# A change to a kernel

A Trainium2 kernel in raw Bass. Each change is traced through the code before it is run; then its result is given, and at the end why.

## The inputs

From the reference program:

~~~python
kernel_name = 'mk_perceiver_d1_seqx_r2_4c6a2c'
~~~

The reference program's inputs, by name, type and shape:

~~~text
x: float32 [2, 512, 512]
ctx_768: float32 [2, 8192, 384]
mask_BxS2_bf1: bool [2, 8192]
L0_xattn_Wq: float32 [512, 512]
L0_xattn_Wk: float32 [384, 512]
L0_xattn_Wv: float32 [384, 512]
L0_xattn_Wo: float32 [512, 512]
L0_attn_Wq_amp: float32 [512, 512]
L0_attn_Wk_amp: float32 [512, 512]
L0_attn_Wq_phi: float32 [512, 512]
L0_attn_Wk_phi: float32 [512, 512]
L0_attn_Wv: float32 [512, 512]
L0_attn_Wo: float32 [512, 512]
L0_attn_score_log_scale: float32 [16]
L0_ffn_w_router: float32 [512, 16]
L0_ffn_w_fc: float32 [16, 512, 256]
L0_ffn_w_gate: float32 [16, 512, 256]
L0_ffn_w_proj: float32 [16, 256, 512]
~~~

## The kernel

This version passes the check below. Parts that the changes do not touch are left out, as marked.

~~~python
from contextlib import ExitStack
import concourse.bass as bass
from concourse import mybir
ALU = mybir.AluOpType
ACT = mybir.ActivationFunctionType
F32 = mybir.dt.float32
F16 = mybir.dt.float16
BF16 = mybir.dt.bfloat16
U32 = mybir.dt.uint32
U8 = mybir.dt.uint8
I32 = mybir.dt.int32
AX = mybir.AxisListType
PI = 3.141592653589793
WS = 64.0
CS = 16.0
# ... lines 16 to 25 stand in the diff
        self.n = 0
    def up(self):
        self.n += 1
        return self.n
class Stage:
    def __init__(self, base, turns, adds):
        self.base, self.turns, self.adds = dict(base), turns, adds
    def at(self, name, i, k=0):
        n = self.adds.get(name, 0)
        return i * n + (self.base[name] + k) if n and self.turns > 1 else self.base[name] + k
# ... lines 36 to 38 left out
def general_stages():
    stages, base = [], dict.fromkeys(GENERAL, 1)
    attend = dict(pe=192, dve=144, act=68, d0=16, d1=16, d2=16, d3=16, d4=16)
# ... lines 42 to 52 stand in the diff
    w = sb("f_w", [128, 4, 512], F32, m1)
    xn = sb("f_xn", [128, 8, 512], F32, m1)
    xT = sb("f_xT", [128, 4, 1024], F32, m1)
# ... lines 56 to 59 left out
    wk = sb("f_wk", [128, 3, 512], F32, m2)
    wv = sb("f_wv", [128, 3, 512], F32, m2)
# ... lines 62 to 65 left out
    m8 = sb("f_m8", [128, 8192], U8, m3)
    mb = sb("f_mb", [128, 8192], F32, m3)
    sc = sb("f_sc", [128, 8192], F32, m3)
# ... lines 69 to 77 left out
    at = sb("f_at", [128, 8, 512], F32, m4)
    aT = sb("f_aT", [128, 4, 128], F32, m4)
# ... lines 80 to 84 left out
    def end(e):
        for k in GENERAL:
            e.wait_ge(f[k], total[k])
    def pe(e):
# ... lines 89 to 145 left out
        for t in range(8):
            if t:
                e.wait_ge(f["dve" if t < 5 else "act"], s_o.at("dve" if t < 5 else "act", 0, t))
            for k in range(4):
                p = e.transpose(ps[:, 0, k * 128:k * 128 + 128], at[:, t, k * 128:k * 128 + 128], ident[:])
            p.then_inc(f["pe"], 1)
            if t < 4:
                e.wait_ge(f["act"], s_o.at("act", 0, t + 1))
                e.wait_ge(f["d0"], s_o.at("d0", 0, 16))
                for k in range(4):
                    p = e.matmul(ps[:, 1, :], aT[:, k, :], wo[:, k, :], start=k == 0, stop=k == 3)
                p.then_inc(f["pe"], 1)
        begin(e, s_b, 0)
        e.wait_ge(f["dve"], s_b.at("dve", 0, 1))
# ... lines 160 to 170 stand in the diff
        e.wait_ge(f["act"], z.at("act", 0, k))
        n = z.adds["dve"] - 4 if z is s_o else 24
        e.tensor_tensor(tmp, dst, dst, ALU.mult).then_inc(f["dve"], 1)
# ... lines 174 to 176 left out
        e.tensor_scalar(tmp, tmp, -0.5, 1.5, ALU.mult, ALU.add).then_inc(f["dve"], 1)
# ... lines 178 to 180 left out
    def dve(e):
        begin(e, s_q, 0)
        e.wait_ge(f["d0"], s_q.at("d0", 0, 16))
        for t in range(8):
            e.bn_stats(st[:, t, 0:6], xs[:, t, :]).then_inc(f["dve"], 1)
# ... lines 186 to 188 left out
            e.tensor_scalar(st[:, t, 0:1], st[:, t, 7:8], 1e-5, None, ALU.add).then_inc(f["dve"], 1)
# ... lines 190 to 217 left out
        for t in range(4):
            e.wait_ge(f["pe"], s_o.at("pe", 0, 2 * t + 2))
            e.tensor_tensor(xs[:, t, :], ps[:, 1, :], xs[:, t, :], ALU.add).then_inc(f["dve"], 1)
        e.wait_ge(f["dve"], s_o.at("dve", 0, 4))
        for t in range(4):
            e.bn_stats(st4[:, t, 0:6], xs[:, t, :]).then_inc(f["dve"], 1)
            e.wait_ge(f["dve"], s_o.at("dve", 0, 4 + 3 * t + 1))
            e.bn_aggr(mv[:, t, :], st4[:, t, 0:6]).then_inc(f["dve"], 1)
            e.wait_ge(f["dve"], s_o.at("dve", 0, 4 + 3 * t + 2))
            e.tensor_scalar(st4[:, t, 6:7], mv[:, t, 1:2], 1e-5, None, ALU.add).then_inc(f["dve"], 1)
        root(e, s_o, 10, st4[:, :, 6], rs[:, 0:4], st4[:, :, 7])
# ... lines 229 to 234 stand in the diff
        e.dma_start(xs[:], A["x"].rearrange("(t p) c -> p t c", p=128)).then_inc(f["d0"], 16)
        e.dma_start(w[:], A["wq"].rearrange("(k p) n -> p k n", p=128)).then_inc(f["d1"], 16)
# ... lines 237 to 239 left out
        e.activation(st[:, :, 1], st[:, :, 1], ACT.Exp, scale=-0.5).then_inc(f["act"], 1)
        for t in range(8):
            e.wait_ge(f["pe"], s_q.at("pe", 0, t + 1))
            e.activation(xT[:, :, t * 128:t * 128 + 128], ps[:, t % 2, :].rearrange("p (k n) -> p k n", k=4),
                         ACT.Copy).then_inc(f["act"], 1)
        for j in range(8):
            e.wait_ge(f["pe"], s_q.at("pe", 0, 9 + j))
            e.activation(qs[:, j, :], ps[:, j, :], ACT.Copy).then_inc(f["act"], 1)
        e.wait_ge(f["act"], s_q.at("act", 0, 18))
        e.dma_start(fx["q"].rearrange("b (g p) q -> p (b g) q", p=128), qs[:]).then_inc(f["d2"], 16)
        begin(e, s_w, 0)
        e.dma_start(wk[:], A["wk"].rearrange("(k p) n -> p k n", p=128)).then_inc(f["d0"], 16)
        e.dma_start(wv[:], A["wv"].rearrange("(k p) n -> p k n", p=128)).then_inc(f["d1"], 16)
# ... lines 253 to 263 left out
        for b, (m, z) in enumerate(((s_m0, s_a0), (s_m1, s_a1))):
            begin(e, m, 0)
            e.dma_start(m8[:], A["maskr"][b].partition_broadcast(128)).then_inc(f["d0"], 16)
            with e.Fori(0, 16) as i:
# ... lines 268 to 275 left out
                for t in range(4):
                    e.wait_ge(f["dve"], z.at("dve", i, 36 * t + 34))
                    e.activation(sc[:], sc[:], ACT.Exp, bias=sm[:, 1:2], accum_out=sm[:, 2:3]).then_inc(f["act"], 1)
                    for k in range(16):
                        e.wait_ge(f["pe"], z.at("pe", i, 48 * t + 17 + 2 * k))
                        e.activation(pT[:, k % 2, :], ps[:, 4 + k % 2, :], ACT.Copy).then_inc(f["act"], 1)
# ... lines 282 to 285 left out
        e.dma_start(wo[:], A["wo"].rearrange("(k p) n -> p k n", p=128)).then_inc(f["d0"], 16)
        e.dma_start(at[:], fx["o"].rearrange("b (t p) c -> p (b t) c", p=128)).then_inc(f["d1"], 16)
        for t in range(8):
            e.wait_ge(f["pe"], s_o.at("pe", 0, 2 * t + 1 if t < 4 else t + 5))
            e.activation(aT[:] if t < 4 else att[:, :, 128 * t - 512:128 * t - 384],
                         ps[:, 0, :].rearrange("p (k n) -> p k n", k=4), ACT.Copy).then_inc(f["act"], 1)
        e.wait_ge(f["dve"], s_o.at("dve", 0, 16))
        e.activation(rs[:, 0:4], st4[:, :, 6], ACT.Ln).then_inc(f["act"], 1)
        e.wait_ge(f["act"], s_o.at("act", 0, 9))
# ... lines 295 to 303 stand in the diff
        e.activation(t1[:], t1[:], ACT.Ln, bias=1.0).then_inc(f["act"], 1)
        end(e)
# ... lines 306 to 311 stand in the diff
    return {"pe": pe, "dve": dve, "act": act, "pool": end, "sp": sp}
def bank_users():
# ... lines 314 to 317 left out
    def unit(kb, u):
        user((kb, u), *(("klo", 4 * kb + u + 1) if u < 4 else ("vev", 4 * kb + u - 3)))
    for u in range(8):
        unit(0, u)
# ... lines 322 to 336 left out
def self_order():
    out, emptied = [], {}
    def fill(banks):
        return tuple(emptied[b] for b in banks if b in emptied)
    def empty(banks, name, value):
# ... lines 342 to 352 stand in the diff
    def qkT(t, w, half):
        out.append(("qkT", t, w, half, fill((2 + half,))))
        empty((2 + half,), ("QT", "KT")[w], 2 * t + half + 1)
    up = (10, 11, 12, 14)
    def ahead(t, slot, begun=False):
        if slot < 4 and not begun:
# ... lines 359 to 365 stand in the diff
                out.append(("xn", t + 1))
        elif slot == 4:
            out.append(("square", t))
            if t < 7:
                turn(t + 1)
        elif slot == 5:
            out.append(("phase", t))
            empty((2, 3), "phi", t + 1)
            out.append(("mean", t))
        elif slot == 6:
            out.append(("tabs", t))
            p4(t, 0)
# ... lines 378 to 383 stand in the diff
        elif slot == 8:
            out.append(("vcopy", t))
            out.append(("norm", t))
        elif slot == 9:
            out.append(("polar", t, 0))
        elif slot == 10:
            qkT(t, 0, 0)
            out.append(("polar", t, 1))
        elif slot == 11:
# ... lines 393 to 421 left out
    late = {4: ["wo0"], 5: ["wo1"], 6: ["x3", "stat"], 7: ["lroot"], 8: ["lnr", "xn3"], 9: ["rT"], 10: ["rC"],
            11: ["router"], 13: ["logit"]}
    def slot(a, k):
# ... lines 425 to 441 left out
    begun, out = out, []
# ... lines 443 to 449 left out
    for p in range(67):
# ... lines 451 to 465 left out
        if p >= 3 and p % 2 == 1:
            n = (p - 3) // 2
            out.append(("value", n))
            if n % 4 == 3:
                out.append(("aT", n // 4))
        if p < 64:
            out.append(("scale", p))
        if a < 8:
            slot(a, k + 1)
    for step in ("wo0", "wo1", "x3", "stat", "lroot", "lnr", "xn3", "rT", "rC", "router", "logit"):
        follow(7, step)
    return begun, out
def score_bank(p):
    return 0 if p >= 56 and p % 2 else 4
# ... lines 480 to 490 stand in the diff
""".split()
def build(nc, A, out):
    ctx = ExitStack()
    with ctx:
        def sem(name):
            return ctx.enter_context(nc.semaphore(name))
        def sb(name, shape, dt, stack=ctx):
            return stack.enter_context(nc.sbuf_tensor(name, shape, dt))
        S = {n: sem(f"s_{n}") for n in SEMS}
        kscr = nc.dram_tensor("kscr", [2, 4, 128, 2, 512], F16).ap()
# ... lines 501 to 503 left out
        fx = {"q": nc.dram_tensor("fq", [2, 512, 512], F32).ap(),
              "k": nc.dram_tensor("fk", [32, 512, 512], F32).ap(),
              "v": nc.dram_tensor("fv", [32, 4, 128, 512], F32).ap(),
              "o": nc.dram_tensor("fo", [2, 512, 512], F32).ap()}
        ps = ctx.enter_context(nc.psum_tensor("ps", [128, 8, 512], F32))
        ident = sb("ident", [128, 128], F32)
# ... lines 510 to 517 left out
        xs = sb("xs", [128, 8, 512], F32)
# ... lines 519 to 522 left out
        mv = sb("mv", [128, 8, 2], F32)
        ve = sb("ve", [128, 8], F32)
        rs = sb("rs", [128, 8], F32)
        rt = sb("rt", [128, 8], F32)
        wsm = sb("wsm", [128, 5, 4, 512], F32)
# ... lines 528 to 530 left out
        wr = sb("wr", [128, 4, 16], F32)
        s1 = ExitStack()
        qst = sb("qst", [128, 16, 512], F16, s1)
# ... lines 534 to 539 stand in the diff
                  for i in range(2))
        khl = wf_[:, 9216:10240].bitcast(F16).rearrange("p (a b c) -> p a b c", a=2, b=2)
        att, wo = xn3[:, 0:4], xn3[:, 4:8]
        bias = sb("bias", [128, 128], F32, s1)
        m8 = sb("m8", [128, 128], U8, s1)
        mx = sb("mx", [128, 8], F32, s1)
        s0 = ExitStack()
        xn = sb("xn", [128, 8, 512], F32, s0)
        xT = sb("xT", [128, 4, 1024], F32, s0)
        wq = sb("wq", [128, 4, 512], F32, s0)
        wraw = sb("wraw", [128, 2, 3, 512], F32, s0)
        qhl = wo.rearrange("p a b -> p (a b)").bitcast(F16).rearrange("p (a b c) -> p a b c", a=4, b=2)
# ... lines 552 to 554 left out
        dn_ = sb("dn_", [128, 2, 512], F32, s1)
        pt = sb("pt", [128, 6, 2, 512], F32, s1)
# ... lines 557 to 576 stand in the diff
        nmx = sb("nmx", [128, 5], F32, s3)
# ... lines 578 to 584 stand in the diff
        w3 = sb("w3", [128, 8, 16], F32, s6)
        oh = sb("oh", [128, 2, 8, 16], F32, s6)
        ohb = sb("ohb", [128, 2, 8, 16], BF16, s6)
# ... lines 588 to 603 left out
        begun, order = self_order()
# ... lines 605 to 610 left out
        def pair(k):
            return ps[:, 2 * k:2 * k + 2, :].rearrange("p a n -> p (a n)")
# ... lines 613 to 618 left out
        def sp(e):
# ... lines 620 to 637 left out
            def k_move(kb, g):
# ... lines 639 to 642 left out
                e.dma_start(kscr[j, g], khl[:, g % 2]).then_inc(S[f"kw{g}"], 16)
                e.wait_ge(S[f"kw{g}"], 16 * (kb + 1))
                if kb > 1:
                    e.wait_ge(S["sc"], 2 * (16 * (kb - 2) + 4 * g + 3) + 2)
                e.dma_start(kst[0:64, j, 4 * g:4 * g + 4, :],
                            kscr[j, g].rearrange("(h r) t k -> (r t) h k", h=4)).then_inc(S[f"kr{g}"], 16)
                e.wait_ge(S[f"kr{g}"], 16 * (kb + 1))
                e.dma_start(kst[64:128, j, 4 * g:4 * g + 4, :],
                            kst[0:64, j, 4 * g:4 * g + 4, :]).then_inc(S[f"ku{g}"], 16)
            e.dma_start(wraw[:, 0], A["wk"].rearrange("(k p) n -> p k n", p=128)).then_inc(S["wk"], 16)
            ctx_load(0)
            e.dma_start(xs[:, 0:4, :], A["x"][0:512, :].rearrange("(t p) c -> p t c", p=128)).then_inc(S["x0"], 16)
# ... lines 655 to 661 stand in the diff
            q_store(0, 0)
            q_load(0, 0)
            k_move(0, 2)
# ... lines 665 to 673 left out
            e.dma_start(esl[:], A["sls"].partition_broadcast(128)).then_inc(S["late"], 16)
            e.dma_start(wr[:], A["router"].rearrange("(k p) n -> p k n", p=128)).then_inc(S["late"], 16)
# ... lines 676 to 682 stand in the diff
                kb, g, ch = i // 16, i // 4 % 4, i % 4
# ... lines 684 to 701 stand in the diff
                    e.dma_start(w, A[n][x].rearrange("(k p) n -> p k n", p=128)).then_inc(S[f"e{x % NW}"], 16)
            e.wait_ge(S["p4"], 8)
# ... lines 704 to 722 left out
        def pool(e):
# ... lines 724 to 742 left out
            e.affine_select(out=maskm[:], in_=maskm[:], compare_op=ALU.is_ge, fill=1e30, base=0,
                            pattern=[[-1, 128]], channel_multiplier=1)
            e.affine_select(out=trib[:], in_=trib[:], compare_op=ALU.is_ge, fill=0.0, base=0,
                            pattern=[[1, 128]], channel_multiplier=-1).then_inc(S["const"], 1)
            e.wait_ge(S["c1"], 16)
            for c in range(3):
                e.tensor_scalar(craw[:, 1, c], craw[:, 1, c], CS, None, ALU.mult).then_inc(S["pool"], 1)
                e.wait_ge(S["pool"], d.up())
                e.tensor_copy(chl[:, 1, 0, c], craw[:, 1, c]).then_inc(S["pool"], 1)
# ... lines 752 to 757 stand in the diff
            for j in range(16):
                e.indirect_dma_start(out=xbuf, out_offset=bass.IndirectOffsetOnAxis(ap=diu[:, j:j + 1], axis=0),
# ... lines 760 to 766 left out
        G = [sem(f"s_g{t}") for t in range(8)]
        def pe(e):
# ... lines 769 to 773 left out
            def unit(kb, u, lo, hi, at):
# ... lines 775 to 778 left out
                for n in range(lo, hi):
                    c, wi, ci_ = PRODUCTS[n]
# ... lines 781 to 851 left out
            def values(i):
                kb, g, ch, n = i // 16, i // 4 % 4, i % 4, i // 4
                if ch == 0 and n > 1:
                    e.wait_ge(S["oac"], n - 1)
                e.wait_ge(S["ex"], 2 * i + 2)
# ... lines 857 to 861 left out
                p.then_inc(S["av"], 1)
            def self_piece(ev):
                what, t = ev[0], ev[1]
                if what in ("turn", "p01", "p23", "p4", "qkT", "wo", "rT", "router", "score"):
                    for name, value in ev[-1]:
                        e.wait_ge(S[name], value)
                if what == "turn":
                    if t == 0:
                        e.wait_ge(S["ex"], 2 * STEPS - 1)
                    e.wait_ge(S["xn"], t + 1)
# ... lines 872 to 896 stand in the diff
                    for k in range(4):
                        c = (8 * w + 4 * half + k) * 128
                        p = e.transpose(ps[:, 2 + half, k * 128:k * 128 + 128], qc[:, c:c + 128], ident[:])
                    p.then_inc(S["qkT"], 1)
                elif what == "project":
                    project(t, ev[2])
                elif what == "score":
# ... lines 904 to 906 left out
                    e.wait_ge(S["QT"], 2 * t + hp // 4 + 1)
                    e.wait_ge(S["KT"], 2 * t + hp // 4 + 1)
# ... lines 909 to 1052 left out
        def act(e):
# ... lines 1054 to 1067 left out
            def evict(kb, u):
# ... lines 1069 to 1076 left out
                else:
                    if kb > 1:
                        e.wait_ge(S["av"], 16 * (kb - 1))
                    e.activation(vt[:, j, u - 4, :], ps[:, at, :], ACT.Copy,
                                 scale=1.0 / (WS * CS)).then_inc(S["vev"], 1)
            table(6)
            e.wait_ge(S["c0"], 16)
            e.activation(chl[:, 0, 0].rearrange(FLAT), craw[:, 0].rearrange(FLAT), ACT.Copy,
                         scale=CS).then_inc(S["hi0"], 1)
# ... lines 1086 to 1095 left out
            def finish(f):
                e.wait_ge(S["dnc"], f + 1)
                e.activation(dn_[:, 1], dn_[:, 0], ACT.Ln).then_inc(S["act"], 1)
                e.wait_ge(S["act"], own.up())
                e.activation(dn_[:, 1], dn_[:, 1], ACT.Exp, scale=-1.0).then_inc(S["dnx"], 1)
            absolute = 0
            def self_piece(ev):
                what, t = ev[0], ev[1]
                nonlocal absolute
                i = t % 2
                if what == "copy":
# ... lines 1107 to 1118 stand in the diff
                    e.activation(t1[:], t1[:], ACT.Exp, scale=-1.0).then_inc(S["act"], 1)
                    absolute = own.up()
                elif what == "ln":
                    e.wait_ge(S["act"], absolute)
# ... lines 1123 to 1129 stand in the diff
                    q3 = qc[:].rearrange("p (h c) -> p h c", c=64)
                    table(18)
                    e.wait_ge(S["p23"], t + 1)
# ... lines 1133 to 1139 stand in the diff
                    e.activation(q3[:, :, 32:64], phi[:].rearrange("p (h c) -> p h c", c=32), ACT.Sin,
                                 scale=PI).then_inc(S["sin"], 1)
                    e.wait_ge(S["tabs"], t + 1)
                    e.activation(q3[:, :, 0:32], t1[:].rearrange("p (h c) -> p h c", c=32), ACT.Sin, bias=hpi[:],
                                 scale=-PI).then_inc(S["cos"], 1)
                    table(6)
                elif what == "qkC" and ev[2] == 0:
                    half = ev[3]
                    e.wait_ge(S["qkT"], 4 * t + half + 1)
                    if t > 2:
                        e.wait_ge(S["score"], 8 * (t - 2))
                    e.activation(QT[:, t % 3, 4 * half:4 * half + 4], ps[:, 2 + half, :].rearrange("p (k n) -> p k n", n=128),
                                 ACT.Copy).then_inc(S["QT"], 1)
                elif what == "prob":
                    p, nk = t, 128 * (t // 8 % 4) + 128
                    e.wait_ge(S["nmx"], p + 1)
                    for h in range(2):
# ... lines 1157 to 1159 left out
                        e.activation(pr[:, s, 0:nk], ps[:, score_bank(p) + h, 0:nk], ACT.Exp, bias=nmx[:, s:s + 1],
                                     scale=-1.0, accum_out=rsum[:, s:s + 1]).then_inc(S["prob"], 1)
# ... lines 1162 to 1182 left out
            for i in range(STEPS):
# ... lines 1184 to 1188 left out
                for half in range(2):
# ... lines 1190 to 1193 left out
                    e.activation(pt[:, (2 * i + half) % 6], ps[:, 2 * half:2 * half + 2, :], ACT.Exp,
                                 bias=bias[:, 4 * kb + ch:4 * kb + ch + 1], scale=SCORE).then_inc(S["ex"], 1)
# ... lines 1196 to 1239 left out
        def dve(e):
# ... lines 1241 to 1250 left out
            def moment(t):
                e.bn_stats(st[:, t, :], xs[:, t, :]).then_inc(S["dve"], 1)
                e.wait_ge(S["dve"], own.up())
                e.bn_aggr(mv[:, t, :], st[:, t, :]).then_inc(S["dve"], 1)
                e.wait_ge(S["dve"], own.up())
            def moments(tiles, var):
                lo, hi = tiles[0], tiles[-1] + 1
                for t in tiles:
                    moment(t)
                e.tensor_scalar(ve[:, lo:hi], mv[:, lo:hi, 1], 1e-5, None, ALU.add).then_inc(S[var], 1)
            def statistics(tiles, var, n, rooted, done):
                lo, hi = tiles[0], tiles[-1] + 1
                moments(tiles, var)
                root(rs[:, lo:hi], ve[:, lo:hi], rt[:, lo:hi], rooted, n, done)
            def wsplit(i):
                w = (wk, wv)[i]
                e.wait_ge(S[("wk", "wv")[i]], 16)
                e.tensor_scalar(w[:, 0], wraw[:, i], WS, None, ALU.mult).then_inc(S["dve"], 1)
                e.wait_ge(S["dve"], own.up())
                e.scalar_tensor_tensor(out=w[:, 1].rearrange(FLAT), in0=wraw[:, i].rearrange(FLAT), scalar=WS,
# ... lines 1271 to 1277 stand in the diff
                    e.tensor_scalar(xn[:, t, :], xs[:, t, :], mv[:, t, 0:1], rs[:, t:t + 1], ALU.subtract,
                                    ALU.mult).then_inc(S["n1"], 1)
            def k_low(kb, u):
                at = 6 + BANK_OF[kb, u] % 2
                e.wait_ge(S["khi"], 4 * kb + u + 1)
                e.scalar_tensor_tensor(out=khl[:, u % 2, 1], in0=ps[:, at, :], scalar=KS / (WS * CS),
                                       in1=khl[:, u % 2, 0], op0=ALU.mult, op1=ALU.subtract).then_inc(S["klo"], 1)
            def queries(b, g):
# ... lines 1286 to 1291 left out
                e.scalar_tensor_tensor(out=qhl[:, g, 1], in0=ps[:, 4 + i % 2, :], scalar=KS, in1=qhl[:, g, 0],
                                       op0=ALU.mult, op1=ALU.subtract).then_inc(S["qlo"], 1)
            wsplit(0)
            e.wait_ge(S["hi0"], 1)
            e.scalar_tensor_tensor(out=chl[:, 0, 1].rearrange(FLAT), in0=craw[:, 0].rearrange(FLAT), scalar=CS,
                                   in1=chl[:, 0, 0].rearrange(FLAT), op0=ALU.mult,
                                   op1=ALU.subtract).then_inc(S["lo0"], 1)
# ... lines 1299 to 1309 left out
            for g in range(4):
                e.wait_ge(S["max1"], g + 1)
# ... lines 1312 to 1317 stand in the diff
            e.tensor_reduce(mx[0:1, 5:6], ps[0:1, 0, 0:128], AX.X, ALU.max).then_inc(S["maxs"], 1)
# ... lines 1319 to 1329 stand in the diff
                probs = pt[:, 2 * i % 6:2 * i % 6 + 2].rearrange("p a b c -> p (a b) c")
                e.wait_ge(S["ex"], 2 * i + 2)
                if i % 256 < 16 and i % 4 == 0:
                    if b:
                        e.wait_ge(S["fin"], g + 1)
                    e.tensor_copy(own_heads, probs).then_inc(S["add"], 1)
                else:
                    e.wait_ge(S["add"], i)
                    e.tensor_tensor(own_heads, own_heads, probs, ALU.add).then_inc(S["add"], 1)
            def drain(n):
                b, g = n // 64, n % 4
                e.wait_ge(S["av"], 4 * n + 4)
                if n % 64 < 4:
                    if b:
                        e.wait_ge(S["att"], g + 1)
                    e.tensor_copy(oacc[:, g, :], ps[:, 4 + n % 2, :]).then_inc(S["oac"], 1)
                else:
                    e.wait_ge(S["oac"], n - 3)
                    e.tensor_tensor(oacc[:, g, :], ps[:, 4 + n % 2, :], oacc[:, g, :], ALU.add).then_inc(S["oac"], 1)
            def finish(b, g):
                f, at = 4 * b + g, 6 + BANK_OF["finish", b, g] % 2
                e.wait_ge(S["fin"], f + 1)
                e.tensor_scalar(dn_[:, 0], ps[:, at, :], 1e-30, 1e30, ALU.max, ALU.min).then_inc(S["dnc"], 1)
                e.tensor_reduce(okf[:, f:f + 1], ps[:, at, :], AX.X, ALU.min)
                e.tensor_reduce(okf[:, 8 + f:9 + f], ps[:, at, :], AX.X, ALU.max).then_inc(S["okr"], 1)
                e.wait_ge(S["dnx"], f + 1)
# ... lines 1356 to 1360 left out
                e.wait_ge(S["oac"], 64 * b + 61 + g)
                if b:
                    e.wait_ge(S["prj"], 4)
                else:
                    e.wait_ge(S["zero"], 256)
                e.scalar_tensor_tensor(out=att[:, g, :], in0=dn_[:, 0], scalar=-1.0, in1=oacc[:, g, :], op0=ALU.mult,
                                       op1=ALU.mult).then_inc(S["att"], 1)
            def project(b, t):
# ... lines 1369 to 1378 stand in the diff
                    e.wait_ge(S["norm"], 3 + t // 4)
                    if t > 1:
                        e.wait_ge(S["turn"], t - 1)
                    e.tensor_scalar(xn2[:, i, :], xs[:, t, :], mv[:, t, 0:1], rs[:, t:t + 1], ALU.subtract,
# ... lines 1383 to 1390 stand in the diff
                    squared = own.up()
                elif what == "mean":
                    e.wait_ge(S["dve"], squared)
                    e.tensor_reduce(ms[:, i, :], t1[:].rearrange("p (h c) -> p h c", c=32), AX.X,
                                    ALU.add).then_inc(S["dve"], 1)
                    e.wait_ge(S["dve"], own.up())
                    e.tensor_scalar(ms[:, i, :], ms[:, i, :], 1.0 / 32, 1e-6, ALU.mult, ALU.add).then_inc(S["ms"], 1)
                elif what == "norm":
                    root(mr[:, i, :], ms[:, i, :], mt[:, i, :], "mroot", t + 1, "msr")
                    e.wait_ge(S["msr"], 2 * t + 1)
                    e.tensor_tensor(mr[:, i, 0:16], mr[:, i, 0:16], esl[:], ALU.mult).then_inc(S["msr"], 1)
                    e.wait_ge(S["msr"], 2 * t + 2)
# ... lines 1403 to 1405 left out
                elif what == "tabs":
                    e.wait_ge(S["phi"], t + 1)
# ... lines 1408 to 1449 left out
                elif what == "x3":
                    e.wait_ge(S["wom"], t + 1)
                    e.tensor_tensor(xs[:, t, :], ps[:, 3, :], xs[:, t, :], ALU.add).then_inc(S["x3"], 1)
# ... lines 1453 to 1455 left out
                elif what == "lnr":
                    root(rs[:, t:t + 1], ve[:, t:t + 1], rt[:, t:t + 1], "lroot", t + 1, "lstat")
                elif what == "xn3":
                    e.wait_ge(S["lstat"], t + 1)
                    e.tensor_scalar(xn3[:, t, :], xs[:, t, :], mv[:, t, 0:1], rs[:, t:t + 1], ALU.subtract,
                                    ALU.mult).then_inc(S["xn3"], 1)
                elif what == "logit":
                    e.wait_ge(S["rM"], t + 1)
# ... lines 1464 to 1470 stand in the diff
                    e.tensor_scalar(esl[:], esl[:], -1.0 / ROOT, None, ALU.mult).then_inc(S["dve"], 1)
                    e.wait_ge(S["dve"], own.up())
                    e.wait_ge(S["x2"], 4)
# ... lines 1474 to 1479 left out
                if i % 16 in (9, 11, 13) and kb < 30:
                    j, c = kb % 2, (i % 16 - 9) // 2
                    e.wait_ge(S["chi"], 3 * kb + c + 1)
                    low = e.scalar_tensor_tensor(out=chl[:, j, 1, c], in0=craw[:, j, c], scalar=CS, in1=chl[:, j, 0, c],
# ... lines 1484 to 1489 stand in the diff
            drain(127)
            finish(1, 3)
            e.wait_ge(S["okr"], 8)
# ... lines 1493 to 1498 left out
            e.scalar_tensor_tensor(out=flg[:, 0:1], in0=flg[:, 2:3], scalar=1e30, in1=flg[:, 1:2], op0=ALU.is_le,
                                   op1=ALU.mult).then_inc(S["flagm"], 1)
            e.wait_ge(S["flagm"], 2)
            e.tensor_reduce(flg[0:1, 1:2], ps[0:1, 6 + BANK_OF["flag"] % 2, 0:128], AX.X, ALU.min).then_inc(S["dve"], 1)
            e.wait_ge(S["dve"], own.up())
            e.tensor_copy(fli[:], flg[0:1, 1:2]).then_inc(S["flag"], 1)
# ... lines 1505 to 1593 left out
def kernel(**inputs):
# ... lines 1595 to 1600 left out
    mask = a["mask_BxS2_bf1"].reshape(128, 128).T
# ... lines 1602 to 1617 left out
~~~

## The check

Each version is built for the chip and then run in the instruction-level simulator with its race detector on. The run must end, and the outputs must be finite and agree with the reference within bounds. A version can fail by a data race, a semaphore race, a deadlock, NaN or inf, wrong values, a read of memory that it has not written, or a refusal by the build. The simulator fills memory that was never written with NaN and refuses most reads of bytes that still belong to an earlier tile.

## Change 1, to the kernel above

~~~diff
--- before.py
+++ after.py
@@ -16,10 +16,13 @@
 KS = 16.0
 ROOT = 32.0 ** 0.5
 SCORE = 1.0 / (KS * KS * ROOT)
+XS = 16.0
+UNIT = 1.0 / (XS * WS)
 BIG = 3.4028234663852886e38
 FLAT = "p k n -> p (k n)"
 STEPS = 512
 PRODUCTS = [(c, wi, ci) for c in range(3) for wi, ci in ((0, 0), (0, 1), (1, 0))]
+CHUNKS = [(c, xi, wi) for c in range(4) for xi, wi in ((0, 0), (0, 1), (1, 0))]
 NW = 7
 class Count:
     def __init__(self):
@@ -42,11 +45,11 @@
     for turns, adds in ((1, dict(pe=16, dve=36, act=18, d0=16, d1=16, d2=16)), (1, dict(d0=16, d1=16)),
                         (32, dict(pe=8, act=8, d0=16, d1=16, d2=16)), (1, dict(dve=1, d0=16)), (16, attend),
                         (1, dict(dve=1, d0=16)), (16, attend), (1, dict(pe=12, act=10, dve=20, d0=16, d1=16)),
-                        (1, dict(pe=3, act=4, dve=1))):
+                        (1, dict(pe=3, act=4, dve=2))):
         stages.append(Stage(base, turns, adds))
         base = stages[-1].after()
     return stages, base
-def general_path(A, S, sem, sb, ps, ident, xs, att, mv, rs, fx, wsm, xn2, xT2, t1):
+def general_path(A, S, sem, sb, ps, ident, xs, att, mv, rs, fx, whl, xn2, xT2, t1):
     f = {k: sem(f"f_{k}") for k in GENERAL}
     (s_q, s_w, s_kv, s_m0, s_a0, s_m1, s_a1, s_o, s_b), total = general_stages()
     m1 = ExitStack()
@@ -160,11 +163,12 @@
         for k in range(4):
             p = e.transpose(ps[:, 0, k * 128:k * 128 + 128], xn2[:, 0, k * 128:k * 128 + 128], ident[:])
         p.then_inc(f["pe"], 1)
-        e.wait_ge(f["act"], s_b.at("act", 0, 1))
+        e.wait_ge(f["dve"], s_b.at("dve", 0, 2))
         for w0 in (0, 2):
-            for m in range(8):
-                n, k = w0 + m // 4, m % 4
-                p = e.matmul(ps[:, n, :], xT2[:, 0, k * 128:k * 128 + 128], wsm[:, n, k, :], start=k == 0, stop=k == 3)
+            for m in range(24):
+                n, (c, xi, wi) = w0 + m // 12, CHUNKS[m % 12]
+                p = e.matmul(ps[:, n, :], xT2[:, 0, xi, c * 128:c * 128 + 128], whl[:, n, wi, c, :], start=m % 12 == 0,
+                             stop=m % 12 == 11)
             p.then_inc(f["pe"], 1)
         end(e)
     def root(e, z, k, src, dst, tmp):
@@ -229,6 +233,9 @@
         begin(e, s_b, 0)
         e.tensor_scalar(xn2[:, 0, :], xs[:, 0, :], mv[:, 0, 0:1], rs[:, 0:1], ALU.subtract,
                         ALU.mult).then_inc(f["dve"], 1)
+        e.wait_ge(f["act"], s_b.at("act", 0, 1))
+        e.scalar_tensor_tensor(out=xT2[:, 0, 1], in0=ps[:, 0, :], scalar=XS, in1=xT2[:, 0, 0], op0=ALU.mult,
+                               op1=ALU.subtract).then_inc(f["dve"], 1)
         end(e)
     def act(e):
         begin(e, s_q, 0)
@@ -295,9 +302,9 @@
         e.activation(rs[:, 0:4], rs[:, 0:4], ACT.Exp, scale=-0.5).then_inc(f["act"], 1)
         begin(e, s_b, 0)
         e.wait_ge(f["pe"], s_b.at("pe", 0, 1))
-        e.activation(xT2[:, 0, :], ps[:, 0, :], ACT.Copy).then_inc(f["act"], 1)
+        e.activation(xT2[:, 0, 0], ps[:, 0, :], ACT.Copy, scale=XS).then_inc(f["act"], 1)
         e.wait_ge(f["pe"], s_b.at("pe", 0, 2))
-        e.activation(t1[:], ps[:, 0:2, :].rearrange("p a n -> p (a n)"), ACT.Abs).then_inc(f["act"], 1)
+        e.activation(t1[:], ps[:, 0:2, :].rearrange("p a n -> p (a n)"), ACT.Abs, scale=UNIT).then_inc(f["act"], 1)
         e.wait_ge(f["act"], s_b.at("act", 0, 2))
         e.activation(t1[:], t1[:], ACT.Exp, scale=-1.0).then_inc(f["act"], 1)
         e.wait_ge(f["act"], s_b.at("act", 0, 3))
@@ -306,6 +313,7 @@
     def sp(e):
         e.wait_ge(S["p23"], 1)
         e.wait_ge(S["abs"], 1)
+        e.wait_ge(S["wsp"], 5)
         for k in GENERAL:
             e.sem_inc(f[k], 1)
         end(e)
@@ -342,11 +350,11 @@
         for b in banks:
             emptied[b] = (name, value)
     def p23(t, n):
-        out.append(("p23", t, 2 * n, 2 * n + 2, fill((2 + n // 2,)) if n % 2 == 0 else ()))
+        out.append(("p23", t, 6 * n, 6 * n + 6, fill((2 + n // 2,)) if n % 2 == 0 else ()))
     def p01(t, n):
-        out.append(("p01", t, 2 * n, 2 * n + 2, fill((n // 2,)) if n % 2 == 0 else ()))
+        out.append(("p01", t, 6 * n, 6 * n + 6, fill((n // 2,)) if n % 2 == 0 else ()))
     def p4(t, n):
-        out.append(("p4", t, 2 * n, 2 * n + 2, fill((1,)) if n == 0 else ()))
+        out.append(("p4", t, 6 * n, 6 * n + 6, fill((1,)) if n == 0 else ()))
     def turn(t):
         out.append(("turn", t, fill((0,))))
         empty((0,), "xTs", t + 1)
@@ -359,7 +367,9 @@
             p23(t, slot)
         if slot < 3:
             out.append((("abs", "exp", "ln")[slot], t))
-        elif slot == 3:
+        if slot == (3 if begun else 2):
+            out.append(("relu", t))
+        if slot == 3:
             out.append(("amp", t))
             empty((0, 1), "amp", t + 1)
             if t < 7:
@@ -378,6 +388,7 @@
         elif slot == 7:
             if t < 7:
                 out.append(("copy", t + 1))
+                out.append(("low", t + 1))
             out.append(("mroot", t))
             p4(t, 1)
             empty((1,), "sv", t + 1)
@@ -480,11 +491,11 @@
 def before_in(bank, j):
     return next((x for x in range(j - 1, -1, -1) if bank(x) == bank(j)), None)
 SEMS = """const
- wk wv x0 x1 wq mask late zero wo2
- c0 c1 qw0 qw1 qw2 qw3 ql0 ql1 ql2 ql3 kw0 kw1 kw2 kw3 kr0 kr1 kr2 kr3 ku0 ku1 ku2 ku3 ws
+ wk wv x0 x1 wq late zero wo2
+ c0 c1 qw0 qw1 qw2 qw3 ql0 ql1 ql2 ql3 kw0 kw1 kw2 kw3 kr0 kr1 kr2 kr3 ku0 ku1 ku2 ku3 ws wsp
  pool dve act hi0 chi lo0 wsplit split var root norm n1 xt xTc qry qlo unit khi klo vev maxs max1 bias esl
- sc ex add av oac fin dnc dnx okr att prj x2 flagm flag zeros
- xn turn xTs p01 abs amp p23 p4 sv ms mroot msr phi tabs sin cos polar qkT QT KT
+ sc ex add av oac fin dnc dnx okr att prj x2 flagm flag
+ xn turn xTh xTs p01 abs amp p23 p4 sv ms mroot msr phi tabs sin cos polar qkT QT KT
  score nmx prob scale pT tcD tcA value aT wom x3 lvar lroot lstat xn3 rT rC rM lg
  e0 e1 e2 e3 e4 e5 e6
  lgs pexp ohb cum dst sct0 xl0 xl1 xl2 xl3 eT xeT up sgx hT dn oe os0 os1 y out
@@ -534,6 +545,9 @@
         kst = sb("kst", [128, 2, 16, 512], F16, s1)
         vt = sb("vt", [128, 2, 4, 512], F32, s1)
         wf_ = wsm[:].rearrange("p a b c -> p (a b c)")
+        whl = wf_.bitcast(F16).rearrange("p (a b c d) -> p a b c d", a=5, b=2, c=4)
+        staged = [x.rearrange("p a b -> p (a b)").bitcast(F32) for x in (kst[:, 0, 0:8], kst[:, 0, 8:16])]
+        staged.append(vt[:, 0].rearrange("p a b -> p (a b)"))
         craw = wf_[:, 0:3072].rearrange("p (a b c) -> p a b c", a=2, b=3)
         chl = wf_[:, 3072:6144].bitcast(F16).rearrange("p (a b c d) -> p a b c d", a=2, b=2, c=3)
         wk, wv = (wf_[:, 6144 + 1536 * i:7680 + 1536 * i].bitcast(F16).rearrange("p (a b c) -> p a b c", a=2, b=3)
@@ -557,20 +571,20 @@
         s1.close()
         lg = sb("lg", [128, 8, 16], F32)
         s3 = ExitStack()
+        t1 = sb("t1", [128, 1024], F32, s3)
+        amp = sb("amp", [128, 2, 1024], F32, s3)
+        aT = sb("aT", [128, 512], F32, s3)
+        aR = sb("aR", [128, 512], F32, s3)
         wo2 = sb("wo2", [128, 4, 512], F32, s3)
-        pr = sb("pr", [128, 4, 512], F32, s3)
         xn2 = sb("xn2", [128, 2, 512], F32, s3)
-        xT2 = sb("xT2", [128, 2, 512], F32, s3)
-        t1 = sb("t1", [128, 1024], F32, s3)
+        xT2 = sb("xT2", [128, 2, 2, 512], F16, s3)
         KT = sb("KT", [128, 8, 1024], F32, s3)
         QT = sb("QT", [128, 3, 8, 128], F32, s3)
         sv = sb("sv", [128, 8, 512], F32, s3)
-        amp = sb("amp", [128, 2, 1024], F32, s3)
         phi = sb("phi", [128, 1024], F32, s3)
         qc = sb("qc", [128, 2048], F32, s3)
         pT = sb("pT", [128, 2, 4, 512], F32, s3)
-        aT = sb("aT", [128, 512], F32, s3)
-        aR = sb("aR", [128, 512], F32, s3)
+        pr = sb("pr", [128, 4, 512], F32, s3)
         ms = sb("ms", [128, 2, 32], F32, s3)
         mr = sb("mr", [128, 2, 32], F32, s3)
         mt = sb("mt", [128, 2, 32], F32, s3)
@@ -578,7 +592,7 @@
         rsum = sb("rsum", [128, 5], F32, s3)
         rsi = sb("rsi", [128, 5], F32, s3)
         s3.close()
-        general = general_path(A, S, sem, sb, ps, ident, xs, att, mv, rs, fx, wsm, xn2, xT2, t1)
+        general = general_path(A, S, sem, sb, ps, ident, xs, att, mv, rs, fx, whl, xn2, xT2, t1)
         s6 = ExitStack()
         wx = sb("wx", [128, 4, 3072], F32, s6)
         pp = sb("pp", [128, 8, 16], F32, s6)
@@ -655,7 +669,7 @@
             e.dma_start(wq[:], A["wq"].rearrange("(k p) n -> p k n", p=128)).then_inc(S["wq"], 16)
             e.dma_start(wraw[:, 1], A["wv"].rearrange("(k p) n -> p k n", p=128)).then_inc(S["wv"], 16)
             e.dma_start(xs[:, 4:8, :], A["x"][512:1024, :].rearrange("(t p) c -> p t c", p=128)).then_inc(S["x1"], 16)
-            e.dma_start(m8[:], A["mask"]).then_inc(S["mask"], 16)
+            e.dma_start(m8[:], A["mask"]).then_inc(S["x1"], 16)
             ctx_load(1)
             k_move(0, 0)
             k_move(0, 1)
@@ -676,7 +690,7 @@
             for g in range(4):
                 e.wait_ge(S[f"qw{g}"], 32)
             e.dma_start(wo, A["wo"].rearrange("(k p) n -> p k n", p=128)).then_inc(S["late"], 16)
-            e.wait_ge(S["zeros"], 1)
+            e.wait_ge(S["bias"], 1)
             for i in range(16):
                 e.dma_start(xbuf[128 * i:128 * i + 128, :], att[:, 0, :]).then_inc(S["zero"], 16)
             for i in range(STEPS):
@@ -684,18 +698,25 @@
                 if i % 16 == 0 and kb < 30:
                     ctx_load(kb + 2)
                 if i == 496:
-                    e.wait_ge(S["unit"], 256)
-                    e.wait_ge(S["split"], 31)
-                    for x in range(4):
-                        e.wait_ge(S[f"kw{x}"], 16 * 32)
-                    for w, n in enumerate(("wqa", "wka", "wqp", "wkp", "wv2")):
-                        e.dma_start(wsm[:, w], A[n].rearrange("(k p) n -> p k n", p=128)).then_inc(S["ws"], 16)
+                    def stage(at, name):
+                        e.dma_start(staged[at].rearrange("p (k n) -> p k n", k=4),
+                                    A[name].rearrange("(k p) n -> p k n", p=128)).then_inc(S["ws"], 16)
+                    e.wait_ge(S["sc"], 2 * 496)
+                    stage(0, "wqa")
+                    stage(1, "wka")
+                    e.wait_ge(S["av"], 496)
+                    stage(2, "wqp")
+                    e.wait_ge(S["wsp"], 1)
+                    stage(0, "wkp")
+                    e.wait_ge(S["wsp"], 3)
+                    stage(2, "wv2")
                 if ch == 3 and kb == 15:
                     q_load(1, g)
                 u = i % 16 // 2
                 if i % 2 and u < 4 and kb < 31:
                     k_move(kb + 1, u)
             choose(e, "sp")
+            e.wait_ge(S["wsp"], 5)
             e.dma_start(wo2[:], A["wo2"].rearrange("(k p) n -> p k n", p=128)).then_inc(S["wo2"], 16)
             def expert_load(x):
                 for w, n in zip(weights(x), ("gate", "fc", "proj")):
@@ -752,6 +773,17 @@
                 e.wait_ge(S["pool"], d.up())
                 i = e.tensor_tensor(chl[:, 1, 1, c], craw[:, 1, c], chl[:, 1, 0, c], ALU.subtract)
             i.then_inc(S["split"], 1)
+            e.wait_ge(S["unit"], 256)
+            for x in range(4):
+                e.wait_ge(S[f"kw{x}"], 16 * 32)
+            for n, at, loaded in ((0, 0, 3), (1, 1, 3), (2, 2, 4), (3, 0, 4), (4, 2, 5)):
+                hi, lo = (whl[:, n, k].rearrange("p c d -> p (c d)") for k in range(2))
+                e.wait_ge(S["ws"], 16 * loaded)
+                e.tensor_scalar(staged[at], staged[at], WS, None, ALU.mult).then_inc(S["pool"], 1)
+                e.wait_ge(S["pool"], d.up())
+                e.tensor_copy(hi, staged[at]).then_inc(S["pool"], 1)
+                e.wait_ge(S["pool"], d.up())
+                e.tensor_tensor(lo, staged[at], hi, ALU.subtract).then_inc(S["wsp"], 1)
             choose(e, "pool")
             e.wait_ge(S["dst"], 1)
             e.wait_ge(S["zero"], 256)
@@ -872,25 +904,19 @@
                     for k in range(4):
                         p = e.transpose(ps[:, 0, k * 128:k * 128 + 128], xn2[:, t % 2, k * 128:k * 128 + 128], ident[:])
                     p.then_inc(S["turn"], 1)
-                elif what in ("p01", "p23"):
+                elif what in ("p01", "p23", "p4"):
                     lo, hi = ev[2], ev[3]
-                    w0 = 2 if what == "p23" else 0
+                    w0, b0, end = {"p01": (0, 0, 24), "p23": (2, 2, 24), "p4": (4, 1, 12)}[what]
                     e.wait_ge(S["xTs"], t + 1)
                     if t == 0:
-                        e.wait_ge(S["ws"], 80)
+                        e.wait_ge(S["wsp"], w0 + lo // 12 + 1)
                         e.wait_ge(S["ex"], 2 * STEPS)
                     for m in range(lo, hi):
-                        n, k = m // 4, m % 4
-                        p = e.matmul(ps[:, w0 + n, :], xT2[:, t % 2, k * 128:k * 128 + 128], wsm[:, w0 + n, k, :],
-                                     start=k == 0, stop=k == 3)
-                    if hi == 8:
+                        n, (c, xi, wi) = m // 12, CHUNKS[m % 12]
+                        p = e.matmul(ps[:, b0 + n, :], xT2[:, t % 2, xi, c * 128:c * 128 + 128], whl[:, w0 + n, wi, c, :],
+                                     start=m % 12 == 0, stop=m % 12 == 11)
+                    if hi == end:
                         p.then_inc(S[what], 1)
-                elif what == "p4":
-                    for k in range(ev[2], ev[3]):
-                        p = e.matmul(ps[:, 1, :], xT2[:, t % 2, k * 128:k * 128 + 128], wsm[:, 4, k, :],
-                                     start=k == 0, stop=k == 3)
-                    if ev[3] == 4:
-                        p.then_inc(S["p4"], 1)
                 elif what == "qkT":
                     w, half = ev[2], ev[3]
                     e.wait_ge(S["polar"], 2 * t + w + 1)
@@ -1107,12 +1133,12 @@
                     e.wait_ge(S["turn"], t + 1)
                     if t > 1:
                         e.wait_ge(S["p4"], t - 1)
-                    e.activation(xT2[:, i, :], ps[:, 0, :], ACT.Copy).then_inc(S["xTs"], 1)
+                    e.activation(xT2[:, i, 0], ps[:, 0, :], ACT.Copy, scale=XS).then_inc(S["xTh"], 1)
                 elif what == "abs":
                     e.wait_ge(S["p01"], t + 1)
                     if t:
                         e.wait_ge(S["cos"], t)
-                    e.activation(t1[:], pair(0), ACT.Abs).then_inc(S["act"], 1)
+                    e.activation(t1[:], pair(0), ACT.Abs, scale=UNIT).then_inc(S["act"], 1)
                     absolute = own.up()
                 elif what == "exp":
                     e.wait_ge(S["act"], absolute)
@@ -1123,7 +1149,7 @@
                     e.activation(t1[:], t1[:], ACT.Ln, bias=1.0).then_inc(S["abs"], 1)
                 elif what == "vcopy":
                     e.wait_ge(S["p4"], t + 1)
-                    e.activation(sv[:, t, :], ps[:, 1, :], ACT.Copy).then_inc(S["sv"], 1)
+                    e.activation(sv[:, t, :], ps[:, 1, :], ACT.Copy, scale=UNIT).then_inc(S["sv"], 1)
                 elif what == "mroot":
                     root(mr[:, i, :], ms[:, i, :], "ms", t + 1, "mroot")
                 elif what == "phase":
@@ -1133,7 +1159,7 @@
                     if t:
                         e.wait_ge(S["tabs"], t)
                         e.wait_ge(S["sin"], t)
-                    e.activation(phi[:], pair(1), ACT.Tanh).then_inc(S["phi"], 1)
+                    e.activation(phi[:], pair(1), ACT.Tanh, scale=UNIT).then_inc(S["phi"], 1)
                     if t:
                         e.wait_ge(S["qkT"], 4 * t)
                     e.wait_ge(S["phi"], t + 1)
@@ -1271,7 +1297,7 @@
                                        in1=w[:, 0].rearrange(FLAT), op0=ALU.mult,
                                        op1=ALU.subtract).then_inc(S["wsplit"], 1)
             def normal(tiles, i):
-                e.wait_ge(S[f"x{i}"], 16)
+                e.wait_ge(S[f"x{i}"], 16 + 16 * i)
                 statistics(tiles, "var", i + 1, "root", "norm")
                 e.wait_ge(S["norm"], i + 1)
                 for t in tiles:
@@ -1312,6 +1338,7 @@
                 e.tensor_reduce(mx[:, g:g + 1], ps[:, 0:4, :], AX.XY, ALU.max).then_inc(S["maxs"], 1)
                 queries(1, g)
             e.memset(hpi[:], PI / 2)
+            e.memset(att[:, 0, :], 0.0)
             e.wait_ge(S["maxs"], 4)
             e.tensor_reduce(mx[:, 4:5], mx[:, 0:4], AX.X, ALU.max).then_inc(S["maxs"], 1)
             e.wait_ge(S["max1"], 5)
@@ -1319,11 +1346,9 @@
             e.wait_ge(S["max1"], 6)
             e.tensor_scalar(mx[:, 6:7], ps[:, 0, 0:1], SCORE, None, ALU.mult).then_inc(S["dve"], 1)
             e.wait_ge(S["dve"], own.up())
-            e.wait_ge(S["mask"], 16)
             e.tensor_scalar(bias[:], m8[:], 1.0, 1e30, ALU.subtract, ALU.mult).then_inc(S["dve"], 1)
             e.wait_ge(S["dve"], own.up())
             e.tensor_scalar(bias[:], bias[:], mx[:, 6:7], None, ALU.subtract).then_inc(S["bias"], 1)
-            e.memset(att[:, 0, :], 0.0).then_inc(S["zeros"], 1)
             def adds(i):
                 b, g = i // 256, i // 4 % 4
                 own_heads = dacc[:, 4 * g:4 * g + 4, :]
@@ -1369,10 +1394,10 @@
                 at = 6 + BANK_OF["project", b, t] % 2
                 e.wait_ge(S["prj"], 4 * b + t + 1)
                 e.tensor_tensor(xs[:, 4 * b + t, :], ps[:, at, :], xs[:, 4 * b + t, :], ALU.add).then_inc(S["x2"], 1)
-            squared = 0
+            squared = relu = 0
             def self_piece(ev):
                 what, t = ev[0], ev[1]
-                nonlocal squared
+                nonlocal squared, relu
                 i = t % 2
                 am = amp[:, i, :].rearrange("p (h c) -> p h c", c=32)
                 if what == "xn":
@@ -1383,8 +1408,16 @@
                                     ALU.mult).then_inc(S["xn"], 1)
                 elif what == "amp":
                     e.wait_ge(S["abs"], t + 1)
-                    e.scalar_tensor_tensor(out=amp[:, i, :], in0=pair(0), scalar=0.0, in1=t1[:], op0=ALU.max,
-                                           op1=ALU.add).then_inc(S["amp"], 1)
+                    e.wait_ge(S["dve"], relu)
+                    e.tensor_tensor(amp[:, i, :], amp[:, i, :], t1[:], ALU.add).then_inc(S["amp"], 1)
+                elif what == "relu":
+                    e.wait_ge(S["p01"], t + 1)
+                    e.tensor_scalar(amp[:, i, :], pair(0), UNIT, 0.0, ALU.mult, ALU.max).then_inc(S["dve"], 1)
+                    relu = own.up()
+                elif what == "low":
+                    e.wait_ge(S["xTh"], t + 1)
+                    e.scalar_tensor_tensor(out=xT2[:, i, 1], in0=ps[:, 0, :], scalar=XS, in1=xT2[:, i, 0], op0=ALU.mult,
+                                           op1=ALU.subtract).then_inc(S["xTs"], 1)
                 elif what == "square":
                     e.wait_ge(S["amp"], t + 1)
                     e.tensor_tensor(t1[:], amp[:, i, :], amp[:, i, :], ALU.mult).then_inc(S["dve"], 1)
@@ -1464,7 +1497,8 @@
                     e.tensor_copy(lg[:, t, :], ps[:, ev[2], 0:16]).then_inc(S["lg"], 1)
             for i in range(STEPS):
                 kb = i // 16
-                if i == 500:
+                if i == 509:
+                    e.wait_ge(S["wsp"], 2)
                     self_piece(("xn", 0))
                 if i == 272:
                     e.wait_ge(S["esl"], 1)
@@ -1484,6 +1518,8 @@
                                                  op0=ALU.mult, op1=ALU.subtract)
                     if c == 2:
                         low.then_inc(S["split"], 1)
+                if i == STEPS - 1:
+                    self_piece(("low", 0))
                 adds(i)
                 if i and i % 4 == 0:
                     drain(i // 4 - 1)
~~~

### Trace

1. Hunks in order.
- Constants `XS`, `UNIT`, `CHUNKS` (12 products per weight).
- Fallback path: `s_b` dve adds 1→2; `whl` replaces `wsm`; PE runs 24 fp16 matmuls per pair, banks 0–3; DVE writes `xT2[:,0,1]` from bank 0; ACT scales; its `sp` waits `wsp` 5.
- `self_order`: ranges 6n; new events `relu`, `low`.
- `SEMS`: `mask`, `zeros` out; `wsp`, `xTh` in.
- `whl` views `wsm`; `staged` views `kst[:,0]`, `vt[:,0]`; `s3` reordered; `xT2` fp16.
- SP: mask load on `x1`; zero stores wait `bias`; five staged loads on `ws`; `wo2` load waits `wsp` 5.
- Pool: hi/lo split into `whl`.
- PE: `p01/p23/p4` merged; ACT: `xTh`, scales.
- DVE: `x1` wait 32; memset moved; `relu`, `amp`, `low`; `xn` 0 moved to i=509.

2. Shapes. `wsm` holds 10240 fp32, which is 20480 fp16 = 5·2·4·512. `kst[:,0,0:8]` is 4096 fp16 = 2048 fp32 = 4·512; `vt[:,0]` is 2048 fp32. `xT2` is 4096 bytes in both versions, so `s3` keeps its size. Pool touches SBUF only. `relu` and `low` each take one PSUM input. Semaphore count is unchanged. All operands are legal.

3. Can a wait on `ws` be met by the wrong loads? Loads: #1 `wqa`, #2 `wka`, #3 `wqp`, #4 `wkp` (issued after `wsp`≥1), #5 `wv2` (after `wsp`≥3). n=0 waits 48; #4 cannot issue before n=0 ends, so 48 means #1–#3. n=2 waits 64; #5 needs `wsp`≥3, set by n=2 itself, so 64 means #1–#4. n=4 waits 80. Every value has one meaning. #4 overwrites `staged[0]` after its last reader (`wsp` 1), #5 overwrites `staged[2]` after `wsp` 3.

4. Are the staged areas free? `sc`≥992 at two increments per step covers steps 0–495; kb=30 (j=0) ends at step 495 and kb=31 uses j=1. The constant fits `k_move`'s `2*(…)+2`. `av`≥496 closes `vt[:,0]` reads, as `evict` does with `16*(kb-1)`. The last `k_move(31,·)` writes j=1.

5. Pool writes `whl` over `craw`, `chl`, `wk`, `wv`, `khl`. It waits `unit` 256 and `kw*` 512. The old `split` 31 wait is gone. It covered DVE's `low`, which reads `craw` and writes `chl[:,j,1]`; the units of kb=31 consume `chl` lo, and 256 = 32·8 units are complete. The unit's wait on `split` is in left-out lines. DVE's `k_low` write of `khl` precedes `kw` stores. Within Pool, each step waits `pool`; the Trainium skill ("GPSIMD Engine Reference") warns that consecutive Pool instructions are no barrier, but n=3 on `staged[0]` follows `ws` 64, whose #4 followed `wsp` 1, and n=4 likewise.

6. Deadlock? Pool needs `unit` 256 and `kw` 512, issued before i=496. SP blocks at i=496 until `wsp` 3; for kb=31 it has no further loads (`kb < 31`, `kb == 15`). DVE at i=509 waits `wsp` 2, which needs only `sc` 992, `av` 496 and Pool. `low` 0 at i=511 waits `xTh` 1 ← `turn` 0 ← `ex` 1023 and `xn` 1 (i=509). `ex` 1023 is step 511 half 0, slot 1022%6=2, last read on DVE by `adds(508)`, issued earlier. ACT's placement of `copy` 0 is left out. No cycle in the printed lines.

7. `x1` now gets two loads; DVE waits 16+16·1 = 32, both done, and `m8` is read after `normal` on that engine. Whether another engine waits on `x1` at 16 is left out.

8. Moved memset. `e.memset(att[:,0,:])` carries no increment; SP waits `bias` 1. The Trainium skill ("PSUM — Partial Sum Buffer") gives the VectorE queue as strict FIFO, and self-waits on `maxs` and `dve` for later instructions lie between, so completion of the `bias` writer follows the memset. It is placed after `queries(1,g)`, which write `qhl` in `wo` = `xn3[:,4:8]`, disjoint from `att`.

9. Reordered `s3` over `s1` bytes. Early `s3` writes: `xn2[:,0]` (i=509), `xT2` (i=511), `t1` in `begun`. `s1` starts with `qst` (16 KiB), `kst` (32 KiB), `vt` (16 KiB). New `s3`: `t1` 0–4, `amp` 4–12, `aT`, `aR` 12–16, `wo2` 16–24, `xn2` 24–28, `xT2` 28–32 KiB. So `wo2` = `staged[0]`, guarded by `wsp` 5; `xn2`, `xT2` = `staged[1]`, guarded by `wsp` 2 at i=509, which `copy` inherits through `xn`→`turn`. `t1`, `amp` lie on `qst`, free after the last score; `p01` 0 waits `ex` 1024. `staged[2]` at 48–56 KiB lies in `KT` columns: each head is 4 KiB, written by `qkC` 0, after `p4(0,0)` on PE waited `wsp` 4+0+1 = 5.

10. PE weight waits at t=0: p01 lo 0,6 → 1; lo 12,18 → 2; p23 → 3, 4; p4 → 5. `start` at m%12==0 matches the `fill` at even n. `p4` gains waits, loses none.

11. `low` against `copy`: both read bank 0, ordered by `xTh`. `turn` still records `xTs`, now raised by the last reader. `xT2[:,i,1]` reuse inherits `p4` t−1 through `xTh`.

12. Does `relu` collide with `abs`? ACT: `wait_ge(S["p01"], t+1)`, at t>0 `cos` t, then `activation(t1, pair(0), Abs)` reads banks 0 and 1, all partitions. DVE: `wait_ge(S["p01"], t+1)` only, then `tensor_scalar(amp, pair(0), …)` reads the same banks. The old DVE read of `pair(0)` came after `wait_ge(S["abs"], t+1)`; in the new code that wait stands in `amp`, after `relu` (slot 2, or slot 3 before `amp` when begun). Is there an indirect edge? For t=0, DVE's predecessors are `low` 0 (`xTh` 1, the `copy` before `abs`), `drain(127)`, `finish(1,3)` with `dnx` 8, and the flag work; if ACT runs `begun`'s `abs` 0 before `finish(7)`, t=0 is ordered. That placement is left out. For t=1, `abs` is slot 0 and `relu` slot 2; between them `ahead` gives DVE nothing that waits on an ACT semaphore raised after `abs` 1. DVE's last printed ACT waits are `xTh` 2 and `mroot` 1, both from earlier slots. Interleaved attention steps (`scale`, which would wait `prob`) could supply an edge, but those lines are left out. In the printed lines both readers are released by the same increment. The same PSUM page states that ScalarE and VectorE on one bank and quadrant collide, read against read included.

13. `amp` buffer reuse: `relu` t overwrites `amp[:,i]` read by `polar` t−2, apparently on DVE with self-waits between. `amp` waits `relu` and `abs`; `empty((0,1),"amp")` thus still covers both bank readers.

14. Fallback: DVE reads bank 0 after `act` 1; PE overwrites it after `dve` 2; counts 2 match. Values: hi+lo with `UNIT` = 1/1024 undoes 16·64; the dropped lo·lo term is about 2⁻²².

15. Weighing. Counts, aliasing and semaphores close. The open fault is step 12: ACT and DVE reading banks 0–1 with no printed ordering, a PSUM bank conflict, which an unseen `prob`→`scale` chain might close. Second come the unincremented memset and a possible `x1` wait at 16. The forecast is a race.

Verdict before the run: it fails with a data race (chance of passing: 45 in 100).

### Result

The version failed with a data race.

~~~text
PsumBankConflict: PSUM bank conflict (core 0): DVE READ(ps) and the earlier Activation READ(ps) both use PSUM bank 0, partitions 0-31, and nothing orders them: the earlier instruction is Activation instruction #1404 and engine DVE is only synchronized with Activation instructions through #1403.
Prior Instruction I-6732 : ACT Activation wait:S[s_p01]>=1 out=[dt.float32@t1_set:[[1024, 128], [1, 1024]]] in=[dt.float32@ps_set:[[4096, 128], [1, 1024]], 0, 0.0009765625, 0] func=ActivationFunctionType.Abs  update:S[s_act]++1
Current Instruction I-27805 : DVE TensorScalarPtr wait:S[s_p01]>=1 out=[dt.float32@amp_set:[[2048, 128], [1, 1024]]] in=[dt.float32@ps_set:[[4096, 128], [1, 1024]], 0.0009765625, 0] op0=AluOpType.mult reverse0=False op1=AluOpType.max reverse1=False apply_transpose=False is_tensor_scalar_addr=False is_scalar_tensor_tensor=False is_tensor_tensor_scan=False negate_second_output=False  update:S[s_dve]++1
~~~

## Trying a fix

Step 12 found this: Activation #1404 is `abs` 0 and the DVE `TensorScalarPtr` is `relu` 0, both released by `s_p01` >= 1 in bank 0. DVE synchronization ends at #1403. `relu` needs the `S["abs"]` wait itself, which covers every tile and adds no semaphore.

~~~diff
--- before.py
+++ after.py
@@ -1412,4 +1412,5 @@
                     e.tensor_tensor(amp[:, i, :], amp[:, i, :], t1[:], ALU.add).then_inc(S["amp"], 1)
                 elif what == "relu":
+                    e.wait_ge(S["abs"], t + 1)
                     e.wait_ge(S["p01"], t + 1)
                     e.tensor_scalar(amp[:, i, :], pair(0), UNIT, 0.0, ALU.mult, ALU.max).then_inc(S["dve"], 1)
~~~

The `ln` piece raises `abs` only after `exp` and `Abs`, so `relu` reads banks 0 and 1 after ACT has finished with them. The order appends `ln` before `relu`, and `amp` already waited for the same count, so a cycle is unlikely. `amp` still follows `relu` and releases both banks. The remaining risk is a later fault among left-out lines that the first message hid, such as an aliasing error in the reordered tiles. Chance of passing: 84 in 100.

The patched version passed the check.

The pass bears out the cause. The printed code shows a cure that orders more than needed: `relu` also waits for `exp` and `ln`, which touch only `t1`, so its overlap with them is given up. The words "`relu` needs the `S["abs"]` wait itself" are false: a signal raised by `Abs` itself would do. No aliasing fault appeared, though no run tested the reordered tiles alone. The patched version was not run on a chip.

## Why change 1 failed

Before the change, the DVE read of `pair(0)` stood in `amp` behind `e.wait_ge(S["abs"], t + 1)`, so ACT had finished with banks 0 and 1. The deciding rule comes from the Trainium skill ("PSUM — Partial Sum Buffer"): ScalarE and VectorE may not use one bank and quadrant at once, read against read included.

A chip would be harmed when the reads overlap (not run): by that page the collision raises an error status and readers mostly get wrong data.

The trace in hindsight. The forecast of a race was right, and step 12 decided it. Step 9 passes over `lg` ([128, 8, 16] F32, 512 bytes a partition), which is allocated between `s1.close()` and `s3`. If allocations stack as that step assumes, its `s3` offsets are 0.5 KiB too low, and equalities such as `wo2` = `staged[0]` are not exact. Its "each head is 4 KiB" is also off: a 128-column transpose of `qc` holds two heads of 64. Step 8 says that the self-waits on `maxs` are for instructions after the memset; the printed one, `maxs` 4, counts the four reductions of the `for g in range(4)` loop, which come before it. Only the waits on `dve` count later instructions. None of these slips bears on the conflict, and the patched version keeps that layout.

The result settles step 12's doubt about t=0: the conflict came with the first `p01` increment, so no indirect edge through `finish(1,3)` ordered it, and the t=1 argument was not needed. The patched version keeps the unincremented memset and the shared `x1`, so step 15's second suspects do not fail the check; that settles nothing for the chip.

Steps 5, 6, 7 and 12 rested on left-out lines; step 9 assumed how allocations stack (the order `qst`, `kst`, `vt` is printed) and step 13 guessed the engine of `polar`.

To carry over. When a VectorE step that reads PSUM is split or moved earlier, list the waits it leaves behind and check that something still orders it against each ScalarE access of the same bank and quadrant. Two readers released by the same producer increment are one such case: they need an order between them, though neither writes.
